# Reworked start and tail of the split-precision GNN kernel: PE warm-up, per-bank finishing and storing of the last group, later h wait in the unrolled rounds

A Trainium2 kernel in raw Bass, reviewed for correctness before it was run.

## The reference

~~~python
import numpy as np
import jax
import jax.numpy as jnp
def _softmax(x, axis=-1):
    return jax.nn.softmax(x, axis=axis)
def _gelu(x):
    return jax.nn.gelu(x, approximate=True)
def _silu(x):
    return jax.nn.silu(x)
def _sigmoid(x):
    return jax.nn.sigmoid(x)
def _layernorm(x, axis=-1, eps=1e-05):
    m = jnp.mean(x, axis=axis, keepdims=True)
    v = jnp.var(x, axis=axis, keepdims=True)
    return (x - m) / jnp.sqrt(v + eps)
def _scatter_add(tgt, idx, src, axis=0):
    return tgt.at[idx].add(src)
def _segment_sum(src, seg, n):
    return jax.ops.segment_sum(src, seg, n)
kernel_name = 'mk_adj_preln_d1_adj_r2_e38114'
def setup_inputs(seed: int=0):
    np.random.seed(seed)
    _w = jnp.asarray
    def _rec_inputs():
        import jax
        import jax.numpy as jnp
        _gk = jax.random.key(seed)
        x = -0.000929 + 1 * jax.random.normal(jax.random.fold_in(_gk, 1), (8192, 128), jnp.float32)
        _w = (1.0 + jnp.arange(8192, dtype=jnp.float32)) ** (-0.5)
        _w = _w / _w.mean()
        _pij = jnp.clip(0.00195312 * _w[:, None] * _w[None, :], 0.0, 1.0)
        _a = jax.random.uniform(jax.random.fold_in(_gk, 2), (8192, 8192)) < _pij
        _a = jnp.logical_or(_a, jnp.eye(8192, dtype=bool))
        _af = _a.astype(jnp.float32)
        _af = _af * jax.random.uniform(jax.random.fold_in(_gk, 3), (8192, 8192), jnp.float32, 0.05, 1)
        adj = _af
        return (x, adj)
    x, adj = _rec_inputs()
    def _L0_gnn_setup():
        import jax, jax.numpy as jnp
        import numpy as np
        N, E, D = (4096, 4096, 128)
        key = jax.random.key(seed)
        k1, k2 = jax.random.split(key)
        X = jax.random.normal(k1, (N, D), dtype=jnp.float32)
        H = jax.random.uniform(k2, (N, E), dtype=jnp.float32)
        return {'X': X, 'H': H}
    _L0_gnn_all = _L0_gnn_setup()
    _L0_gnn_in = {k: v for k, v in _L0_gnn_all.items() if k in ()}
    del _L0_gnn_all
    return {'x': x, 'adj': adj}
def reference(x, adj):
    import jax
    import jax.numpy as jnp
    def _L0_gnn_ref(X, H):
        import jax, jax.numpy as jnp
        import numpy as np
        N, E, D = (4096, 4096, 128)
        msg = jnp.matmul(H.T, X)
        inv_deg = 1.0 / H.sum(axis=0)
        inv_deg = jnp.where(jnp.isinf(inv_deg), 0.0, inv_deg)
        return msg * inv_deg[:, None]
    h = jnp.maximum(_layernorm(x, axis=-1), 0.0)
    x = x + _L0_gnn_ref(h, adj)
    return x
_drawn_inputs = setup_inputs
def setup_inputs(seed=0):
    import zlib
    import numpy as np
    out = dict(_drawn_inputs(seed))
    spreads = {}
    factors = {}
    for name, (base, spread) in spreads.items():
        noise = np.random.default_rng([zlib.crc32(name.encode()), seed]).standard_normal(out[name].shape)
        drawn = base * np.exp(spread * noise) if base else spread * noise
        out[name] = jnp.asarray(drawn.astype(out[name].dtype))
    for name, factor in factors.items():
        out[name] = (out[name] * factor).astype(out[name].dtype)
    return out
~~~

## The kernel before

This version passed the check below.

~~~python
from contextlib import ExitStack
import numpy as np
import concourse.bass as bass
from concourse import mybir
ALU = mybir.AluOpType
ACT = mybir.ActivationFunctionType
F32 = mybir.dt.float32
F32R = mybir.dt.float32r
P = 128
EPS = 1e-5
FLT_MAX = float(np.finfo(np.float32).max)
BANKS = 8
BANK = 512
RAW = 6
RING = 3
def build_gnn_kernel(nc: bass.Bass, x: bass.AP, adj: bass.AP, out: bass.AP):
    N, D = x.shape
    TILES = N // P
    GROUP_COLS = 2048
    GROUPS = N // GROUP_COLS
    BLOCKS = GROUP_COLS // P
    SPLIT_BLOCKS = 10
    SPLIT_COLS = SPLIT_BLOCKS * P
    WHOLE_BLOCKS = BLOCKS - SPLIT_BLOCKS
    SUM_W = D + 1
    PER_BANK = BANK // SUM_W
    SPLIT_BANKS = -(-SPLIT_COLS // BANK)
    WHOLE_BANKS = -(-WHOLE_BLOCKS // PER_BANK)
    WHOLE_BANK0 = 2 * SPLIT_BANKS
    HEAD = TILES % RAW
    ITERS = TILES // RAW
    assert D == P and RAW % RING == 0 and 0 < HEAD <= RAW
    assert WHOLE_BANK0 + WHOLE_BANKS <= BANKS and WHOLE_BLOCKS == WHOLE_BANKS * PER_BANK
    pieces = [(c, min(BANK, SPLIT_COLS - c)) for c in range(0, SPLIT_COLS, BANK)]
    DEG0 = pieces[-1][1]
    PER_PIECE = BANK // P
    x_parts = [0, HEAD, HEAD + RAW, HEAD + 3 * RAW, HEAD + 5 * RAW, HEAD + 7 * RAW, TILES]
    stretches = [(1, 3), (3, 5), (5, ITERS)]
    assert DEG0 + SPLIT_BLOCKS <= BANK and PER_PIECE * (SPLIT_BANKS - 1) < SPLIT_BLOCKS
    adj_tiles = adj.rearrange("(t p) e -> p t e", p=P)
    x_tiles = x.rearrange("(t p) d -> p t d", p=P)
    out_tiles = out.rearrange("(t p) d -> p t d", p=P)
    with ExitStack() as ctx:
        def sb(name, shape, dt=F32):
            return ctx.enter_context(nc.sbuf_tensor(name, shape, dt))
        def sem(name):
            return ctx.enter_context(nc.semaphore(name))
        adj_raw = sb("adj_raw", [P, RAW, GROUP_COLS])
        adj_hi = sb("adj_hi", [P, RING, SPLIT_COLS], F32R)
        adj_lo = sb("adj_lo", [P, RING, SPLIT_COLS], F32R)
        x_sb = sb("x_sb", [P, TILES, D])
        h_all = sb("h_all", [P, TILES, 2 * SUM_W])
        h_parts = h_all[:, :, :].rearrange("p t (a w) -> p t a w", w=SUM_W)
        h_rounded = sb("h_rounded", [P, RAW, D], F32R)
        h_fixed = sb("h_fixed", [P, RING, 2, D], F32R)
        deg_part = sb("deg_part", [P, 2, SPLIT_COLS])
        split_sums = sb("split_sums", [P, SPLIT_COLS])
        whole_sums = sb("whole_sums", [P, WHOLE_BANKS, PER_BANK * SUM_W])
        identity = sb("identity", [P, P])
        one = sb("one", [P, 1])
        head_stats = sb("head_stats", [P, HEAD, 6])
        head_moments = sb("head_moments", [P, HEAD, 2])
        row_sum = sb("row_sum", [P, RAW])
        square_sum = sb("square_sum", [P, RAW])
        minus_share = sb("minus_share", [P, RAW])
        share = sb("share", [P, RAW])
        eps = sb("eps", [P, RAW])
        minus_half = sb("minus_half", [P, RAW])
        neg_mean = sb("neg_mean", [P, RAW])
        var = sb("var", [P, RAW])
        var_eps = sb("var_eps", [P, RAW])
        rstd = sb("rstd", [P, RAW])
        shift = sb("shift", [P, RAW])
        inv_deg = sb("inv_deg", [P, BLOCKS])
        inv_clamped = sb("inv_clamped", [P, BLOCKS])
        inv_finite = sb("inv_finite", [P, BLOCKS])
        inv_used = sb("inv_used", [P, BLOCKS])
        sums = ctx.enter_context(nc.psum_tensor("sums", [P, BANKS, BANK], F32))
        adj_landed = [sem(f"adj_landed{k}") for k in range(RAW)]
        x_landed = [sem(f"x_landed{n}") for n in range(len(x_parts) - 1)]
        hi_ready = sem("hi_ready")
        lo_ready = sem("lo_ready")
        deg_added = sem("deg_added")
        multiplied = sem("multiplied")
        whole_final = sem("whole_final")
        degrees_final = sem("degrees_final")
        split_final = sem("split_final")
        whole_copied = sem("whole_copied")
        split_copied = sem("split_copied")
        turned = sem("turned")
        finished = sem("finished")
        whole_finished = sem("whole_finished")
        full_banks_finished = sem("full_banks_finished")
        constants_set = sem("constants_set")
        ones_set = sem("ones_set")
        head_step = sem("head_step")
        head_var_ready = sem("head_var_ready")
        sums_ready = sem("sums_ready")
        mean_ready = sem("mean_ready")
        squares_ready = sem("squares_ready")
        var_ready = sem("var_ready")
        rstd_ready = sem("rstd_ready")
        shift_ready = sem("shift_ready")
        relu_ready = sem("relu_ready")
        rounded_ready = sem("rounded_ready")
        h_ready = sem("h_ready")
        inv_step = sem("inv_step")
        stored = sem("stored")
        block = ctx.enter_context(nc.Block())
        def tile_of(i, k):
            return k if i is None else HEAD + RAW * i + k
        def unit(g, i, k):
            return g * TILES + tile_of(i, k)
        def slot(g, i, k, slots):
            return (g * TILES + (k if i is None else HEAD + k)) % slots
        def uses(g, i, k):
            if i is None:
                return (g * TILES + k) // RAW + 1
            return (g * TILES + HEAD + k) // RAW + i + 1
        def wait_back(eng, semaphore, g, i, k, back):
            if g > 0 or not (i is None or isinstance(i, int)) or tile_of(i, k) >= back:
                eng.wait_ge(semaphore, unit(g, i, k) - back + 1)
        def chunk_tiles(i):
            return (0, HEAD) if i is None else (HEAD + RAW * i, RAW)
        def chunk_after(i, n=1):
            return n - 1 if i is None else i + n
        def wait_chunk(eng, semaphore, i):
            eng.wait_ge(semaphore, 1 if i is None else i + 2)
        def wait_scale(eng, semaphore, i):
            eng.wait_ge(semaphore, i + 1)
        def split_bank(g, b):
            return SPLIT_BANKS * (g % 2) + b
        def whole_bank_sums(b=slice(0, WHOLE_BANKS)):
            return sums[:, WHOLE_BANK0 + b.start:WHOLE_BANK0 + b.stop, 0:PER_BANK * SUM_W]
        def degree_columns(g):
            return sums[:, split_bank(g if g < GROUPS - 1 else g + 1, SPLIT_BANKS - 1),
                        DEG0:DEG0 + SPLIT_BLOCKS]
        @block.sync
        def _(sp):
            def load_adj(g, i, k):
                s = slot(g, i, k, RAW)
                sp.dma_start(adj_raw[:, s, :],
                             adj_tiles[:, tile_of(i, k), g * GROUP_COLS:(g + 1) * GROUP_COLS]
                             ).then_inc(adj_landed[s], 16)
            def reload(g, i, k0, k1):
                for k in range(k0, k1):
                    wait_back(sp, multiplied, g, i, k, RAW)
                    wait_back(sp, deg_added, g, i, k, RAW)
                    load_adj(g, i, k)
            def load_x(n):
                rows = slice(x_parts[n], x_parts[n + 1])
                sp.dma_start(x_sb[:, rows, :], x_tiles[:, rows, :]).then_inc(x_landed[n], 16)
            load_x(0)
            reload(0, None, 0, 1)
            load_x(1)
            reload(0, None, 1, 3)
            reload(0, None, 3, HEAD)
            load_x(2)
            reload(0, 0, 0, RAW)
            for n, (i0, i1) in enumerate(stretches):
                load_x(3 + n)
                with sp.Fori(i0, i1) as i:
                    reload(0, i, 0, RAW)
            for g in range(1, GROUPS):
                reload(g, None, 0, HEAD)
                reload(g, 0, 0, RAW)
                reload(g, 1, 0, RAW)
                sp.wait_ge(finished, g)
                sp.dma_start(out_tiles[:, (g - 1) * BLOCKS:g * BLOCKS, :],
                             x_sb[:, (g - 1) * BLOCKS:g * BLOCKS, :]).then_inc(stored, 16)
                with sp.Fori(2, ITERS) as i:
                    reload(g, i, 0, RAW)
            t0 = (GROUPS - 1) * BLOCKS
            full = PER_PIECE * (SPLIT_BANKS - 1)
            for finished_part, count, b0, b1 in ((whole_finished, GROUPS, SPLIT_BLOCKS, BLOCKS),
                                                 (full_banks_finished, 1, 0, full),
                                                 (finished, GROUPS, full, SPLIT_BLOCKS)):
                sp.wait_ge(finished_part, count)
                sp.dma_start(out_tiles[:, t0 + b0:t0 + b1, :],
                             x_sb[:, t0 + b0:t0 + b1, :]).then_inc(stored, 16)
            sp.wait_ge(stored, 16 * (GROUPS + 2))
        @block.gpsimd
        def _(pool):
            def chunk_scale(i):
                n = chunk_tiles(i)[1]
                wait_scale(pool, sums_ready, i)
                nc.gpsimd.tensor_tensor(neg_mean[:, 0:n], row_sum[:, 0:n], minus_share[:, 0:n],
                                        ALU.mult).then_inc(mean_ready, 1)
                wait_scale(pool, squares_ready, i)
                nc.gpsimd.tensor_tensor(var[:, 0:n], square_sum[:, 0:n], share[:, 0:n],
                                        ALU.mult).then_inc(var_ready, 1)
                pool.wait_ge(var_ready, 2 * i + 1)
                nc.gpsimd.tensor_tensor(var_eps[:, 0:n], var[:, 0:n], eps[:, 0:n],
                                        ALU.add).then_inc(var_ready, 1)
                pool.wait_ge(var_ready, 2 * i + 2)
                pool.wait_ge(relu_ready, i + 1)
                nc.gpsimd.tensor_tensor(rstd[:, 0:n], var_eps[:, 0:n], minus_half[:, 0:n],
                                        ALU.pow).then_inc(rstd_ready, 1)
                wait_chunk(pool, rstd_ready, i)
                nc.gpsimd.tensor_tensor(shift[:, 0:n], neg_mean[:, 0:n], rstd[:, 0:n],
                                        ALU.mult).then_inc(shift_ready, 1)
            for constant, value in ((minus_share, -1.0 / D), (share, 1.0 / D), (eps, EPS),
                                    (minus_half, -0.5), (identity, 0.0)):
                nc.gpsimd.memset(constant[:, :], value).then_inc(constants_set, 1)
            nc.gpsimd.memset(one[:, :], 1.0).then_inc(ones_set, 1)
            pool.wait_ge(constants_set, 5)
            nc.gpsimd.affine_select(out=identity[:, :], in_=identity[:, :], compare_op=ALU.not_equal,
                                    fill=1.0, base=0, pattern=[[-1, P]],
                                    channel_multiplier=1).then_inc(ones_set, 1)
            pool.wait_ge(head_var_ready, 1)
            nc.gpsimd.tensor_tensor(rstd[:, 0:HEAD], var_eps[:, 0:HEAD], minus_half[:, 0:HEAD],
                                    ALU.pow).then_inc(rstd_ready, 1)
            pool.wait_ge(rstd_ready, 1)
            with pool.Fori(0, ITERS) as i:
                chunk_scale(i)
        @block.scalar
        def _(act):
            def sum_rows(i):
                t0, n = chunk_tiles(i)
                for k in range(n):
                    last = nc.scalar.activation(h_all[:, t0 + k, 0:D], x_sb[:, t0 + k, :], ACT.Copy,
                                                accum_out=row_sum[:, k:k + 1])
                last.then_inc(sums_ready, 1)
            def sum_squares(i):
                t0, n = chunk_tiles(i)
                for k in range(n):
                    last = nc.scalar.activation(h_all[:, t0 + k, 0:D], x_sb[:, t0 + k, :], ACT.Square,
                                                bias=neg_mean[:, k:k + 1],
                                                accum_out=square_sum[:, k:k + 1])
                last.then_inc(squares_ready, 1)
            def normalise(i):
                t0, n = chunk_tiles(i)
                for k in range(n):
                    last = nc.scalar.activation(h_all[:, t0 + k, 0:D], x_sb[:, t0 + k, :], ACT.Relu,
                                                bias=shift[:, k:k + 1], scale=rstd[:, k:k + 1])
                last.then_inc(relu_ready, 1)
            def round_h(i):
                t0, n = chunk_tiles(i)
                nc.scalar.activation(h_rounded[:, 0:n, :], h_all[:, bass.ds(t0, n), 0:D],
                                     ACT.Copy).then_inc(rounded_ready, 1)
            def round_adj(g, i, k):
                s = slot(g, i, k, RING)
                if g == 0 and k == 0 and i is not None:
                    wait_chunk(act, h_ready, i)
                act.wait_ge(adj_landed[slot(g, i, k, RAW)], 16 * uses(g, i, k))
                wait_back(act, multiplied, g, i, k, RING)
                nc.scalar.activation(adj_hi[:, s, :], adj_raw[:, slot(g, i, k, RAW), 0:SPLIT_COLS],
                                     ACT.Copy).then_inc(hi_ready, 1)
                if g == 0 and k == 0 and i is None:
                    act.wait_ge(h_ready, 1)
                nc.scalar.activation(h_fixed[:, s, :, :], h_parts[:, tile_of(i, k), :, 0:D],
                                     ACT.Copy).then_inc(hi_ready, 1)
            def copy_whole(g):
                act.wait_ge(whole_final, g + 1)
                if g > 0:
                    act.wait_ge(whole_finished, g)
                for b in range(WHOLE_BANKS):
                    last = nc.scalar.activation(whole_sums[:, b:b + 1, :],
                                                whole_bank_sums(slice(b, b + 1)), ACT.Copy)
                last.then_inc(whole_copied, 1)
            def copy_split(g):
                for b, (c, w) in enumerate(pieces):
                    if b < SPLIT_BANKS - 1:
                        act.wait_ge(split_final, (SPLIT_BANKS - 1) * g + b + 1)
                    else:
                        act.wait_ge(multiplied, (g + 1) * TILES)
                    nc.scalar.activation(split_sums[:, c:c + w], sums[:, split_bank(g, b), 0:w],
                                         ACT.Copy).then_inc(split_copied, 1)
            def iteration(g, i, next_h=False, later_h=False):
                after, later = chunk_after(i), chunk_after(i, 2)
                for k in range(RAW):
                    if next_h and k == 1:
                        wait_scale(act, shift_ready, after)
                    if next_h and k == 2:
                        wait_chunk(act, relu_ready, after)
                    if later_h and k == 5:
                        wait_scale(act, mean_ready, later)
                    round_adj(g, i, k)
                    if next_h and k == 1:
                        normalise(after)
                    if next_h and k == 2:
                        round_h(after)
                    if later_h and k == 4:
                        sum_rows(later)
                    if later_h and k == 5:
                        sum_squares(later)
            act.wait_ge(relu_ready, 1)
            round_h(None)
            round_adj(0, None, 0)
            act.wait_ge(x_landed[1], 16)
            sum_rows(0)
            round_adj(0, None, 1)
            act.wait_ge(mean_ready, 1)
            sum_squares(0)
            round_adj(0, None, 2)
            round_adj(0, None, 3)
            act.wait_ge(shift_ready, 1)
            normalise(0)
            act.wait_ge(relu_ready, 2)
            round_h(0)
            round_adj(0, 0, 0)
            act.wait_ge(x_landed[2], 16)
            sum_rows(1)
            round_adj(0, 0, 1)
            act.wait_ge(mean_ready, 2)
            sum_squares(1)
            round_adj(0, 0, 2)
            act.wait_ge(shift_ready, 2)
            round_adj(0, 0, 3)
            normalise(1)
            act.wait_ge(relu_ready, 3)
            round_adj(0, 0, 4)
            round_h(1)
            sum_rows(2)
            act.wait_ge(mean_ready, 3)
            round_adj(0, 0, 5)
            sum_squares(2)
            assert HEAD == 4 and RAW == 6
            for n, (i0, i1) in enumerate(stretches):
                act.wait_ge(x_landed[3 + n], 16)
                with act.Fori(i0, min(i1, ITERS - 2)) as i:
                    iteration(0, i, True, True)
            iteration(0, ITERS - 2, True)
            iteration(0, ITERS - 1)
            for g in range(1, GROUPS):
                for k in range(HEAD):
                    round_adj(g, None, k)
                    if k == 1:
                        copy_whole(g - 1)
                    if k == 2:
                        copy_split(g - 1)
                with act.Fori(0, ITERS) as i:
                    iteration(g, i)
            copy_split(GROUPS - 1)
        @block.vector
        def _(dve):
            def head_relu():
                dve.wait_ge(x_landed[0], 16)
                for k in range(HEAD):
                    nc.vector.bn_stats(head_stats[:, k, :], x_sb[:, k, :]).then_inc(head_step, 1)
                for k in range(HEAD):
                    dve.wait_ge(head_step, k + 1)
                    nc.vector.bn_aggr(head_moments[:, k, :], head_stats[:, k, :]).then_inc(head_step, 1)
                dve.wait_ge(head_step, 2 * HEAD)
                nc.vector.tensor_scalar(var_eps[:, 0:HEAD], head_moments[:, :, 1], EPS, None,
                                        ALU.add).then_inc(head_var_ready, 1)
                for k in range(HEAD):
                    nc.vector.tensor_scalar(h_all[:, k, 0:D], x_sb[:, k, :], head_moments[:, k, 0:1],
                                            None, ALU.subtract).then_inc(head_step, 1)
                dve.wait_ge(head_step, 3 * HEAD)
                dve.wait_ge(rstd_ready, 1)
                for k in range(HEAD):
                    last = nc.vector.tensor_scalar(h_all[:, k, 0:D], h_all[:, k, 0:D],
                                                   rstd[:, k:k + 1], 0.0, ALU.mult, ALU.max)
                last.then_inc(relu_ready, 1)
            def chunk_h_lo(i):
                t0, n = chunk_tiles(i)
                wait_chunk(dve, rounded_ready, i)
                nc.vector.tensor_tensor(h_all[:, bass.ds(t0, n), SUM_W:SUM_W + D],
                                        h_all[:, bass.ds(t0, n), 0:D],
                                        h_rounded[:, 0:n, :].bitcast(F32), ALU.subtract).then_inc(h_ready, 1)
            def split_adj(g, i, k):
                s, raw = slot(g, i, k, RING), slot(g, i, k, RAW)
                dve.wait_ge(hi_ready, 2 * unit(g, i, k) + 1)
                wait_back(dve, multiplied, g, i, k, RING)
                nc.vector.tensor_tensor(adj_lo[:, s, :], adj_raw[:, raw, 0:SPLIT_COLS],
                                        adj_hi[:, s, :].bitcast(F32), ALU.subtract).then_inc(lo_ready, 1)
            def add_degrees(g, i, k):
                part = deg_part[:, g % 2, :]
                adj_cols = adj_raw[:, slot(g, i, k, RAW), 0:SPLIT_COLS]
                if i is None and k == 0:
                    if g >= 2:
                        dve.wait_ge(degrees_final, g - 1)
                    nc.vector.tensor_copy(part, adj_cols).then_inc(deg_added, 1)
                else:
                    wait_back(dve, deg_added, g, i, k, 1)
                    nc.vector.tensor_tensor(part, part, adj_cols, ALU.add).then_inc(deg_added, 1)
            steps = [0]
            def step(instruction):
                steps[0] += 1
                instruction.then_inc(inv_step, 1)
                dve.wait_ge(inv_step, steps[0])
            def inverse(degrees, b0, banks, per_bank):
                def used(values):
                    return values[:, b0:b0 + banks * per_bank].rearrange("p (b j) -> p b j", j=per_bank)
                step(nc.vector.reciprocal(used(inv_deg), degrees))
                step(nc.vector.tensor_scalar(used(inv_clamped), used(inv_deg), FLT_MAX, -FLT_MAX,
                                             ALU.min, ALU.max))
                step(nc.vector.tensor_tensor(used(inv_finite), used(inv_deg), used(inv_clamped),
                                             ALU.is_equal))
                step(nc.vector.tensor_tensor(used(inv_used), used(inv_clamped), used(inv_finite),
                                             ALU.mult))
            def finish_block(g, b, total):
                rows = g * BLOCKS + b
                return nc.vector.scalar_tensor_tensor(
                    out=x_sb[:, rows, :], in0=total, scalar=inv_used[:, b:b + 1], in1=x_sb[:, rows, :],
                    op0=ALU.mult, op1=ALU.add)
            def finish_whole(g, bank_sums):
                whole = bank_sums.rearrange("p b (j w) -> p b j w", w=SUM_W)
                inverse(whole[:, :, :, D], SPLIT_BLOCKS, WHOLE_BANKS, PER_BANK)
                for j in range(WHOLE_BLOCKS):
                    last = finish_block(g, SPLIT_BLOCKS + j, whole[:, j // PER_BANK, j % PER_BANK, 0:D])
                last.then_inc(whole_finished, 1)
            def inverse_split(g):
                inverse(degree_columns(g).rearrange("p (b j) -> p b j", b=1), 0, 1, SPLIT_BLOCKS)
            def finish_split(g, b0, b1):
                for b in range(b0, b1):
                    bank, c = b // PER_PIECE, (b % PER_PIECE) * P
                    if b == b0 or b % PER_PIECE == 0:
                        dve.wait_ge(turned, SPLIT_BANKS * g + bank + 1)
                    last = finish_block(g, b, sums[:, split_bank(g, bank), c:c + P])
                if b1 == SPLIT_BLOCKS:
                    last.then_inc(finished, 1)
                return last
            def finish_during(g, k):
                if k == 0:
                    dve.wait_ge(whole_copied, g)
                    finish_whole(g - 1, whole_sums[:, :, :])
                else:
                    if k == 1:
                        dve.wait_ge(turned, SPLIT_BANKS * g)
                        inverse_split(g - 1)
                    finish_split(g - 1, 2 * k - 2, 2 * k)
            def iteration(g, i, count, h_behind=None, finish=False):
                for k in range(count):
                    split_adj(g, i, k)
                    add_degrees(g, i, k)
                    if k == h_behind:
                        chunk_h_lo(chunk_after(i))
                    if finish:
                        finish_during(g, k)
            nc.vector.memset(h_all[:, :, D:D + 1], 1.0).then_inc(ones_set, 1)
            head_relu()
            chunk_h_lo(None)
            iteration(0, None, HEAD, h_behind=HEAD - 1)
            iteration(0, 0, RAW, h_behind=4)
            with dve.Fori(1, ITERS - 1) as i:
                iteration(0, i, RAW, h_behind=3)
            iteration(0, ITERS - 1, RAW)
            for g in range(1, GROUPS):
                iteration(g, None, HEAD)
                iteration(g, 0, RAW, finish=True)
                with dve.Fori(1, ITERS) as i:
                    iteration(g, i, RAW)
            dve.wait_ge(whole_final, GROUPS)
            finish_whole(GROUPS - 1, whole_bank_sums())
            dve.wait_ge(degrees_final, GROUPS)
            inverse_split(GROUPS - 1)
            full = PER_PIECE * (SPLIT_BANKS - 1)
            finish_split(GROUPS - 1, 0, full).then_inc(full_banks_finished, 1)
            finish_split(GROUPS - 1, full, SPLIT_BLOCKS)
        @block.tensor
        def _(pe):
            def nothing(j):
                pass
            def multiply_whole(g, i, k, first, last):
                if first and g > 0:
                    pe.wait_ge(whole_copied, g)
                raw, t = slot(g, i, k, RAW), tile_of(i, k)
                for j in range(WHOLE_BLOCKS):
                    c = SPLIT_COLS + j * P
                    w = (j % PER_BANK) * SUM_W
                    mm = nc.tensor.matmul(sums[:, WHOLE_BANK0 + j // PER_BANK, w:w + SUM_W],
                                          adj_raw[:, raw, c:c + P], h_all[:, t, 0:SUM_W],
                                          start=first and j % PER_BANK == 0, stop=last,
                                          skip_group_check=True)
                return mm
            def multiply_split(g, i, k, first, last, between=nothing):
                if first and g >= 2:
                    pe.wait_ge(finished, g - 1)
                s = slot(g, i, k, RING)
                h_hi, h_low = h_fixed[:, s, 0, :], h_fixed[:, s, 1, :]
                for p, (weights, start) in enumerate(((h_hi, first), (h_low, False))):
                    for b, (c, w) in enumerate(pieces):
                        nc.tensor.matmul(sums[:, split_bank(g, b), 0:w], weights, adj_hi[:, s, c:c + w],
                                         start=start, stop=False, skip_group_check=True)
                        between(p * SPLIT_BANKS + b)
                pe.wait_ge(lo_ready, unit(g, i, k) + 1)
                for b, (c, w) in enumerate(pieces):
                    mm = nc.tensor.matmul(sums[:, split_bank(g, b), 0:w], h_hi, adj_lo[:, s, c:c + w],
                                          start=False, stop=last, skip_group_check=True)
                    if last and b < SPLIT_BANKS - 1:
                        mm.then_inc(split_final, 1)
                    if b < SPLIT_BANKS - 1:
                        between(2 * SPLIT_BANKS + b)
                return mm
            def multiply(g, i, k, first=False, last=False, between=nothing):
                if g == 0 and k == 0:
                    wait_chunk(pe, relu_ready, i)
                pe.wait_ge(hi_ready, 2 * unit(g, i, k) + 1)
                if first and g > 0:
                    pe.wait_ge(hi_ready, 2 * unit(g, i, k) + 2)
                    mm = multiply_split(g, i, k, first, last, between)
                    mm = multiply_whole(g, i, k, first, last)
                else:
                    mm = multiply_whole(g, i, k, first, last)
                    if last:
                        mm.then_inc(whole_final, 1)
                    pe.wait_ge(hi_ready, 2 * unit(g, i, k) + 2)
                    mm = multiply_split(g, i, k, first, last, between)
                mm.then_inc(multiplied, 1)
            def sum_degrees(g, j):
                mm = nc.tensor.matmul(degree_columns(g)[:, j:j + 1],
                                      deg_part[:, g % 2, j * P:(j + 1) * P], one[:, :],
                                      start=True, stop=True, skip_group_check=True)
                if j == SPLIT_BLOCKS - 1:
                    mm.then_inc(degrees_final, 1)
            def turn_block(g, j):
                b, c = j // PER_PIECE, (j % PER_PIECE) * P
                if c == 0:
                    pe.wait_ge(split_copied, SPLIT_BANKS * g + b + 1)
                mm = nc.tensor.transpose(sums[:, split_bank(g, b), c:c + P],
                                         split_sums[:, j * P:(j + 1) * P], identity[:, :])
                if c + P == pieces[b][1]:
                    mm.then_inc(turned, 1)
            def two_degrees(g, j):
                for d in range(2 * j, min(2 * j + 2, SPLIT_BLOCKS)):
                    sum_degrees(g, d)
            BETWEEN = 3 * SPLIT_BANKS - 1
            pe.wait_ge(ones_set, 3)
            for g in range(GROUPS):
                for k in range(HEAD):
                    if g > 0 and k == 2:
                        pe.wait_ge(deg_added, g * TILES)
                        pe.wait_ge(split_copied, SPLIT_BANKS * g)
                        multiply(g, None, k, between=lambda j: sum_degrees(g - 1, j))
                        for j in range(BETWEEN, SPLIT_BLOCKS):
                            sum_degrees(g - 1, j)
                    elif g > 0 and k == 3:
                        multiply(g, None, k, between=lambda j: turn_block(g - 1, j))
                        for j in range(BETWEEN, SPLIT_BLOCKS):
                            turn_block(g - 1, j)
                    else:
                        multiply(g, None, k, first=(k == 0))
                with pe.Fori(0, ITERS - 1) as i:
                    for k in range(RAW):
                        multiply(g, i, k)
                for k in range(RAW - 1):
                    multiply(g, ITERS - 1, k)
                if g < GROUPS - 1:
                    multiply(g, ITERS - 1, RAW - 1, last=True)
            g = GROUPS - 1
            pe.wait_ge(deg_added, GROUPS * TILES)
            pe.wait_ge(finished, g)
            multiply(g, ITERS - 1, RAW - 1, last=True, between=lambda j: two_degrees(g, j))
            for j in range(SPLIT_BLOCKS):
                turn_block(g, j)
_INS = ["x", "adj"]
_OUTS = [((8192, 128), "float32")]
def kernel(**inputs):
    import numpy as _np
    import concourse.bacc as _bacc
    from concourse import mybir as _mybir
    from concourse.bass_utils import run_bass_kernel_spmd as _run
    nc = _bacc.Bacc("TRN2", target_bir_lowering=False, num_devices=1)
    arrays, args = {}, []
    for name in _INS:
        a = _np.ascontiguousarray(inputs[name])
        arrays[f"in_{name}_dram"] = a
        args.append(nc.dram_tensor(f"in_{name}_dram", a.shape, _mybir.dt.from_np(a.dtype), kind="ExternalInput").ap())
    for i, (shape, dtype) in enumerate(_OUTS):
        dt = _mybir.dt.from_np(_np.dtype(dtype))
        args.append(nc.dram_tensor(f"out_{i}_dram", shape, dt, kind="ExternalOutput").ap())
    build_gnn_kernel(nc, *args)
    r = _run(nc, [arrays], core_ids=[0])
    return r.results[0]["out_0_dram"]
~~~

## The change

The change shortens both ends of the kernel. Throwaway identity matmuls keep TensorE busy before the first real tile arrives, and in the unrolled rounds ScalarE rounds the adjacency tile before it waits for the low part of h. In the last tile of each group the split products run bank by bank, so the first bank is final early. In the last group that bank is copied, transposed and finished while the remaining products run, and each finished bank is stored on its own.

~~~diff
--- before.py
+++ after.py
@@ -89,9 +89,9 @@
         split_copied = sem("split_copied")
         turned = sem("turned")
         finished = sem("finished")
         whole_finished = sem("whole_finished")
-        full_banks_finished = sem("full_banks_finished")
+        bank_finished = sem("bank_finished")
         constants_set = sem("constants_set")
         ones_set = sem("ones_set")
         head_step = sem("head_step")
         head_var_ready = sem("head_var_ready")
@@ -170,16 +170,19 @@
                              x_sb[:, (g - 1) * BLOCKS:g * BLOCKS, :]).then_inc(stored, 16)
                 with sp.Fori(2, ITERS) as i:
                     reload(g, i, 0, RAW)
             t0 = (GROUPS - 1) * BLOCKS
-            full = PER_PIECE * (SPLIT_BANKS - 1)
-            for finished_part, count, b0, b1 in ((whole_finished, GROUPS, SPLIT_BLOCKS, BLOCKS),
-                                                 (full_banks_finished, 1, 0, full),
-                                                 (finished, GROUPS, full, SPLIT_BLOCKS)):
-                sp.wait_ge(finished_part, count)
-                sp.dma_start(out_tiles[:, t0 + b0:t0 + b1, :],
-                             x_sb[:, t0 + b0:t0 + b1, :]).then_inc(stored, 16)
-            sp.wait_ge(stored, 16 * (GROUPS + 2))
+            sp.wait_ge(whole_finished, GROUPS)
+            sp.dma_start(out_tiles[:, t0 + SPLIT_BLOCKS:, :],
+                         x_sb[:, t0 + SPLIT_BLOCKS:, :]).then_inc(stored, 16)
+            for b, (c, w) in enumerate(pieces):
+                if b < SPLIT_BANKS - 1:
+                    sp.wait_ge(bank_finished, b + 1)
+                else:
+                    sp.wait_ge(finished, GROUPS)
+                rows = slice(t0 + c // P, t0 + (c + w) // P)
+                sp.dma_start(out_tiles[:, rows, :], x_sb[:, rows, :]).then_inc(stored, 16)
+            sp.wait_ge(stored, 16 * (GROUPS + SPLIT_BANKS))
         @block.gpsimd
         def _(pool):
             def chunk_scale(i):
                 n = chunk_tiles(i)[1]
@@ -239,16 +242,17 @@
                 nc.scalar.activation(h_rounded[:, 0:n, :], h_all[:, bass.ds(t0, n), 0:D],
                                      ACT.Copy).then_inc(rounded_ready, 1)
             def round_adj(g, i, k):
                 s = slot(g, i, k, RING)
-                if g == 0 and k == 0 and i is not None:
+                in_loop = not (i is None or isinstance(i, int))
+                if g == 0 and k == 0 and in_loop:
                     wait_chunk(act, h_ready, i)
                 act.wait_ge(adj_landed[slot(g, i, k, RAW)], 16 * uses(g, i, k))
                 wait_back(act, multiplied, g, i, k, RING)
                 nc.scalar.activation(adj_hi[:, s, :], adj_raw[:, slot(g, i, k, RAW), 0:SPLIT_COLS],
                                      ACT.Copy).then_inc(hi_ready, 1)
-                if g == 0 and k == 0 and i is None:
-                    act.wait_ge(h_ready, 1)
+                if g == 0 and k == 0 and not in_loop:
+                    wait_chunk(act, h_ready, i)
                 nc.scalar.activation(h_fixed[:, s, :, :], h_parts[:, tile_of(i, k), :, 0:D],
                                      ACT.Copy).then_inc(hi_ready, 1)
             def copy_whole(g):
                 act.wait_ge(whole_final, g + 1)
@@ -445,13 +449,16 @@
             dve.wait_ge(whole_final, GROUPS)
             finish_whole(GROUPS - 1, whole_bank_sums())
             dve.wait_ge(degrees_final, GROUPS)
             inverse_split(GROUPS - 1)
-            full = PER_PIECE * (SPLIT_BANKS - 1)
-            finish_split(GROUPS - 1, 0, full).then_inc(full_banks_finished, 1)
-            finish_split(GROUPS - 1, full, SPLIT_BLOCKS)
+            for b in range(SPLIT_BANKS - 1):
+                finish_split(GROUPS - 1, b * PER_PIECE,
+                             (b + 1) * PER_PIECE).then_inc(bank_finished, 1)
+            finish_split(GROUPS - 1, (SPLIT_BANKS - 1) * PER_PIECE, SPLIT_BLOCKS)
         @block.tensor
         def _(pe):
+            BETWEEN = 3 * SPLIT_BANKS - 1
+            WARM_UP = 22
             def nothing(j):
                 pass
             def multiply_whole(g, i, k, first, last):
                 if first and g > 0:
@@ -469,21 +476,24 @@
                 if first and g >= 2:
                     pe.wait_ge(finished, g - 1)
                 s = slot(g, i, k, RING)
                 h_hi, h_low = h_fixed[:, s, 0, :], h_fixed[:, s, 1, :]
-                for p, (weights, start) in enumerate(((h_hi, first), (h_low, False))):
-                    for b, (c, w) in enumerate(pieces):
-                        nc.tensor.matmul(sums[:, split_bank(g, b), 0:w], weights, adj_hi[:, s, c:c + w],
-                                         start=start, stop=False, skip_group_check=True)
-                        between(p * SPLIT_BANKS + b)
-                pe.wait_ge(lo_ready, unit(g, i, k) + 1)
-                for b, (c, w) in enumerate(pieces):
-                    mm = nc.tensor.matmul(sums[:, split_bank(g, b), 0:w], h_hi, adj_lo[:, s, c:c + w],
-                                          start=False, stop=last, skip_group_check=True)
-                    if last and b < SPLIT_BANKS - 1:
+                products = ((h_hi, adj_hi), (h_low, adj_hi), (h_hi, adj_lo))
+                if last:
+                    order = [(p, b) for b in range(SPLIT_BANKS) for p in range(3)]
+                else:
+                    order = [(p, b) for p in range(3) for b in range(SPLIT_BANKS)]
+                for j, (p, b) in enumerate(order):
+                    (weights, moving), (c, w) = products[p], pieces[b]
+                    if j == order.index((2, 0)):
+                        pe.wait_ge(lo_ready, unit(g, i, k) + 1)
+                    mm = nc.tensor.matmul(sums[:, split_bank(g, b), 0:w], weights, moving[:, s, c:c + w],
+                                          start=first and p == 0, stop=last and p == 2,
+                                          skip_group_check=True)
+                    if last and p == 2 and b < SPLIT_BANKS - 1:
                         mm.then_inc(split_final, 1)
-                    if b < SPLIT_BANKS - 1:
-                        between(2 * SPLIT_BANKS + b)
+                    if j < BETWEEN:
+                        between(j)
                 return mm
             def multiply(g, i, k, first=False, last=False, between=nothing):
                 if g == 0 and k == 0:
                     wait_chunk(pe, relu_ready, i)
@@ -512,13 +522,19 @@
                 mm = nc.tensor.transpose(sums[:, split_bank(g, b), c:c + P],
                                          split_sums[:, j * P:(j + 1) * P], identity[:, :])
                 if c + P == pieces[b][1]:
                     mm.then_inc(turned, 1)
-            def two_degrees(g, j):
-                for d in range(2 * j, min(2 * j + 2, SPLIT_BLOCKS)):
-                    sum_degrees(g, d)
-            BETWEEN = 3 * SPLIT_BANKS - 1
+            def between_last(j):
+                if 2 * j < SPLIT_BLOCKS:
+                    for d in range(2 * j, min(2 * j + 2, SPLIT_BLOCKS)):
+                        sum_degrees(GROUPS - 1, d)
+                if j == 3 * (SPLIT_BANKS - 1) - 1:
+                    for d in range(PER_PIECE):
+                        turn_block(GROUPS - 1, d)
             pe.wait_ge(ones_set, 3)
+            for _ in range(WARM_UP):
+                mm = nc.tensor.matmul(sums[:, split_bank(1, 0), 0:P], identity[:, :], identity[:, :],
+                                      start=True, stop=True, skip_group_check=True)
             for g in range(GROUPS):
                 for k in range(HEAD):
                     if g > 0 and k == 2:
                         pe.wait_ge(deg_added, g * TILES)
@@ -541,10 +557,10 @@
                     multiply(g, ITERS - 1, RAW - 1, last=True)
             g = GROUPS - 1
             pe.wait_ge(deg_added, GROUPS * TILES)
             pe.wait_ge(finished, g)
-            multiply(g, ITERS - 1, RAW - 1, last=True, between=lambda j: two_degrees(g, j))
-            for j in range(SPLIT_BLOCKS):
+            multiply(g, ITERS - 1, RAW - 1, last=True, between=between_last)
+            for j in range(PER_PIECE, SPLIT_BLOCKS):
                 turn_block(g, j)
 _INS = ["x", "adj"]
 _OUTS = [((8192, 128), "float32")]
 def kernel(**inputs):
~~~

## The check

The check is the build for the chip, then a run in the instruction-level simulator with its race detector on. The run must end, and the outputs must be finite and agree with the reference within bounds. The ways it can end:

A. it passes
B. a data race: two accesses to the same memory (SBUF, PSUM or DRAM) that nothing orders, a PSUM bank conflict among them
C. a semaphore race: a wait that different increments can meet, or an increment or clear that is not ordered with a wait and can change what the wait sees
D. deadlock or hang: instructions wait on each other for ever, whether the build finds the cycle, the simulator stops, or the run times out
E. NaN or inf turns up in an output or on the way
F. wrong values: finite, but they differ from the reference by more than the check allows
G. a read of memory that was never written or still holds another tile's data, or an access out of bounds
H. the build refuses the kernel: no space, an operand or instruction that the hardware rules do not allow, or a check of the builder such as low-precision accumulation
I. the chip stops the program with an error

## The review, before the run

The constants are TILES=64, GROUPS=4, SPLIT_BLOCKS=10, SPLIT_BANKS=3, HEAD=4, ITERS=10. `pieces` is (0,512), (512,512), (1024,256). Group 3 accumulates in banks 3 to 5, its whole blocks use banks 6 and 7, and its degrees go to bank 2.

**Least trusted place: transposes inside the last multiply.**
- With `last`, the order is (0,0),(1,0),(2,0),(0,1),(1,1),(2,1),(0,2),(1,2),(2,2). `order.index((2, 0))` is 2, so the `lo_ready` wait precedes every use of `adj_lo`.
- Groups 0 to 2 leave `split_final` at 6. Group 3 raises it to 7 after j=2 and to 8 after j=5.
- At j=5 `between_last` calls `turn_block(3, 0..3)`, which waits for `split_copied` ≥ 10. ScalarE's copy of bank 3 needs `split_final` ≥ 7, already issued by PE.
- Of PE's increments, ScalarE's last `round_adj` needs only `multiplied` ≥ 253, so it reaches that copy. There is no cycle.
- The third copy needs `multiplied` ≥ 256. That increment sits on the (2,2) matmul, ahead of `turn_block(3, 8)`, which waits for 12.
- The transposes overwrite bank 3 after its products stopped at j=2 and after ScalarE's copy. The Trainium skill's PSUM page says a first matmul clears written-bits for its own 2 KiB bank only. Open sums in bank 5 therefore keep their bits, and `sum_degrees` touches only bank 2.

**Bank conflicts in the tail.**
- While PE writes banks 3 to 5 and 2, DVE reads banks 6 and 7 after `whole_final` ≥ 4.
- DVE reads bank 2 only after `degrees_final` ≥ 4, raised by d=9 at j=4. `pe.wait_ge(finished, g)` already protects group 2's data there.
- DVE reads banks 3, 4 and 5 after `turned` ≥ 10, 11 and 12. The increments fall on blocks 3, 7 and 9.
- ScalarE copies a bank only after its last product. No engine pair meets on a bank.

**Ordinary multiplies.** The non-last order has (2,0) at index 6, and `between` runs for j=0..7, exactly as before. The start flag stays on p=0 and each bank's accumulation order is unchanged, so the numerics match. `BETWEEN` is now defined before use.

**Stores.**
- `bank_finished` receives two in-order DVE increments, on blocks 3 and 7. Neither call has `b1 == SPLIT_BLOCKS`, so neither also increments `finished`.
- `finished` reaches 4 on block 9.
- The rows stored are 58:64, 48:52, 52:56 and 56:58, which are disjoint and complete.
- There are three group stores plus four tail stores, which is 7 = `GROUPS + SPLIT_BANKS`. The final wait needs all 112 counts.

**Later h wait.**
- In unrolled rounds `adj_hi` is written before `wait_chunk(act, h_ready, i)`. That write does not touch h.
- Its slot is protected by `wait_back(act, multiplied, g, i, k, RING)`, and `multiplied` implies the DVE read through PE's `lo_ready` wait.
- The `h_fixed` copy still follows the wait.
- `hi_ready` at 2u+1 may now precede `h_ready`. PE then reads only `h_all[:, t, 0:SUM_W]`, guarded by `relu_ready` and `ones_set`, while `chunk_h_lo` writes columns 129 to 256.
- `round_h` for the next chunk still comes after the wait, so `h_rounded` is not overwritten early.
- DVE produces the awaited `h_ready` in the preceding round, so moving the wait creates no deadlock.

**Warm-up.**
- `pe.wait_ge(ones_set, 3)` needs all three increments, including the `affine_select` that completes `identity`, so no unwritten bytes are read.
- The 22 fp32 matmuls write bank 3, columns 0:128. Nobody reads them.
- Group 1's first product on that bank is a later PE instruction with `start=True`, which discards the result. The Trainium skill's TensorE page says matmuls complete in program order.
- The output fits one bank, and the fp32 operands match dtypes already used.

**Build.** The number of semaphores is unchanged, no tensor grows, and no slice leaves its tensor.

Chances: A 90%, B 3%, C 1%, D 2%, E 0.5%, F 1.5%, G 0.5%, H 1%, I 0.5%.
Forecast: A

## The result

The version passed the check.

## Which parts matter

Each of these was run through the same check:

- the change without its part at lines 473 to 485 (from `for p, (weights, start) in enumerate(((h_hi, first), (h_low, False))):`) of the kernel before: deadlocked ("DeadlockException: Deadlock detected! / simulate(): machine quiescent with 44 timeline(s) still parked — deadlock: /   core 0 I-2163: parked on SemWait { wait: SyncWait { sync_type: semaphore, id: 118, ant_name: Some("split_final"), wait_mode: sem_ge_imm, wait_value: Some(7), wait_reg: None }, receive_overhead_ns: 8 }")

## Why

The riskiest place is the transposes issued inside the last multiply, and the run with a part left out shows what they depend on. `between_last` calls `turn_block(GROUPS - 1, d)` for four blocks when `j == 3 * (SPLIT_BANKS - 1) - 1`, which is j=5. The first of these runs `pe.wait_ge(split_copied, SPLIT_BANKS * g + b + 1)`, which is 10 for g=3. Groups 0 to 2 leave `split_copied` at 9, so the tenth count must come from ScalarE copying bank 3. That copy first waits for `split_final` at `(SPLIT_BANKS - 1) * g + b + 1`, which is 7.

In the new order for `last`, the products run (0,0), (1,0), (2,0), then the same for banks 1 and 2. The increment `mm.then_inc(split_final, 1)` for bank 3 stands at j=2, ahead of `between(5)` in PE's code. PE has therefore issued what ScalarE needs before PE parks.

With the part at lines 473 to 485 left out, the old loops stay. They call `between(p * SPLIT_BANKS + b)` for p=0 and p=1 over all three banks, so j=5 falls after the second pass. The `adj_lo` products and their `split_final` increments stand after it. PE, at `turn_block`, then waits for a copy that ScalarE has not made. ScalarE waits for an increment that PE reaches only after that wait. The tool reports exactly `ant_name: Some("split_final")` with `wait_value: Some(7)`. The early transposes at j=5 thus need the bank-by-bank order; the order does not need them.

The reorder keeps the numbers. Each bank still receives products 0, 1 and 2 in that order, with `start=first and p == 0` and `stop=last and p == 2`. `pe.wait_ge(lo_ready, unit(g, i, k) + 1)` moves with `order.index((2, 0))`: j=2 in the last tile, j=6 elsewhere. A wait fixed at j=6 would have let the last tile of groups 0 to 2 read `adj_lo` at j=2 with no order on DVE's write (not run); in group 3 PE has already waited for `deg_added`, which DVE raises after that write.

The early transposes overwrite bank 3 while bank 5 still holds an open sum. As the review noted, a start clears written-bits only within its own 2 KiB bank. Bank 3 is free to overwrite because its products have ended and `split_copied` at 10 shows that ScalarE has read it. DVE reads it only after `turned` reaches 10, raised on block 3. Degree sums go to bank 2, are complete at j=4, and PE writes that bank no more.

The stores balance. DVE raises `bank_finished` on blocks 3 and 7 and `finished` on block 9. Three group stores and four tail stores give 112, and `16 * (GROUPS + SPLIT_BANKS)` is 112. Keeping the old `16 * (GROUPS + 2)`, 96, would have let the final wait pass before all seven stores had landed (not run).

The later h wait is safe because only the `adj_hi` write and the two waits in front of that write moved ahead of it. `h_fixed` is still copied after `wait_chunk(act, h_ready, i)`. PE's early read of `h_all[:, t, 0:SUM_W]` is guarded by `relu_ready` and, for the column of ones, by `ones_set`, and does not touch the columns that `chunk_h_lo` writes.

The warm-up reads `identity` after `pe.wait_ge(ones_set, 3)`, whose three increments are all required. Its result in bank 3 is discarded by group 1's `start`.

The warm-up, the h wait and the stores were not run apart. Their safety rests on the pass of the whole and on this reading. No run above shows how much time any part saves.

## On a chip

The pass does not show that 22 warm-up matmuls raise the PE clock on a chip: the Trainium skill's TensorE page says the activity window is about 3.4 µs and free-running, so the effect varies with its phase. It also shows no real timing of the tail, so the gain from copying and storing bank by bank is open; nothing shown measures it.

## The review in hindsight

The forecast of a pass was right. The deciding step was: "Group 3 raises it to 7 after j=2 and to 8 after j=5", followed by the check that `turn_block(3, 0..3)` waits for `split_copied` ≥ 10 only after that increment is issued.

That is the very dependence the run without the reorder exposed, down to the semaphore and the value 7. Naming it the place that deserves the least trust was also borne out, since the old product order there deadlocks.

The review did not spell out that the early transposes depend on the new order. Its count contains the reason, so this is a gap in wording and not in the check.

## What to carry to other kernels

When an engine gets a new wait in the middle of its own instruction stream, list every increment the other side needs. Check that those this engine issues stand earlier in its code order, and that those from other engines do not depend on anything this engine does after the wait. Work the semaphore values out for the trip in question, as with `split_final` 7 against `split_copied` 10 here. When a change both reorders work and inserts a callback by index, treat the two as one: the same callback index under the old order deadlocked.
